# A change to a kernel

A Trainium2 kernel in raw Bass. Each change is traced through the code before it is run; then its result is given, and at the end why.

## The inputs

From the reference program:

~~~python
kernel_name = 'mk_conv_attn_hybrid_d2_conv_nhwc512_r4_eaf68a'
~~~

The reference program's inputs, by name, type and shape:

~~~text
x: float32 [16, 16, 16, 128]
L0_conv_w_qkv: float32 [1536, 128]
L0_conv_pos_embedding: float32 [15, 15]
L0_conv_w_out: float32 [128, 512]
L0_conv_b_out: float32 [128]
L1_attn_w_qkv: float32 [128, 384]
L1_attn_b_qkv: float32 [384]
L1_attn_w_out: float32 [128, 128]
L1_attn_b_out: float32 [128]
L1_ffn_router_w: float32 [8, 128]
L1_ffn_router_b: float32 [8]
L1_ffn_fc1_w: float32 [8, 512, 128]
L1_ffn_fc1_b: float32 [8, 512]
L1_ffn_fc2_w: float32 [8, 128, 256]
L1_ffn_fc2_b: float32 [8, 128]
~~~

## The kernel

This version passes the check below. Parts that the changes do not touch are left out, as marked.

~~~python
import numpy as np
import concourse.bass as bass
from concourse import mybir
from contextlib import ExitStack
B, C = 16, 128
TOK = 256
NTOK = B * TOK
H0, D0 = 16, 32
NCH = H0 * D0 // 128
WIN = 64
NWIN = TOK // WIN
H1, D1 = 8, 16
PAD1 = 32
QK1 = 2 * C
W1COLS = 2 * QK1 + H1 * PAD1
E, HID, TOPK = 8, 256, 2
NFC = E * HID // 128
TS = 256
NS = TS // 128
REGION = NTOK
NULL_ROW = E * REGION
NT = (TOPK * NTOK - E) // TS + E
ROW = C + 2
WT = 4 * 128 + 2 * C + 5
STG = 4
XB = 6
YB = 3
GRP = 512
NGRP = NTOK // GRP
MAXT = NTOK // TS
PBUFS = 4
AU, BU = 4, 8
GU = 10
QUAD = 4
PTBUFS = 6
SCALE0 = D0 ** -0.5
SCALE1 = C ** -0.5
EPS = 1e-5
C0_DMAS, C1_DMAS, F_DMAS = (2 + NCH) * 16, 22 * 16, 16
GN_FIRST = B // 4
class Image:
    def __init__(self, j, half, par):
        self.j, self.half, self.par = j, half, par
    def cols(self, width):
        return slice(self.j * width, (self.j + 1) * width)
def wait(eng, sem, value):
    if value <= 0:
        return
    eng.wait_ge(sem, value)
def chunk_use(n):
    return n + n // NCH
def value_use(pr):
    return (NCH + 1) * pr + NCH
def steps_back(J, prev, n, back):
    k = n - back
    if k >= 0:
        return [] if J is None else [(J, k)]
    return [] if prev is None else [(prev, k + BU)]
def four_heads(J, prev, n):
    return [(x, k - QUAD + 1) for x, k in steps_back(J, prev, n, 3)] if n % QUAD == 2 else []
def turned(J, prev, n):
    if n % 2:
        return []
    u = n // 2 - 1
    return [(x, u % AU) for x in ((J if u >= 0 else prev),) if x is not None]
def applied(J, prev, n):
    return turned(J, prev, n - 1) if n % 2 else []
def collected(J, prev, n):
    if n % 2:
        return []
    return applied(J, prev, n - 1) if n else ([] if prev is None else [(prev, 2)])
def values_made(G, A, n):
    if n % NCH:
        return []
    return [(x, (n // NCH - 1) % 2) for x in ((G if n else A),) if x is not None]
def hybrid_kernel(nc, x_tok, x_ch, w0, wo0, bo0, pos, mask, ident_d, gmat_d, sel_d, iota_d,
                  w1, bq1, bk1, bv1, wo1, bo1, rw, rb, f1, f1b, f2, f2b, out):
    f32, f32r, u32 = mybir.dt.float32, mybir.dt.float32r, mybir.dt.uint32
    ALU, ACT, AX = mybir.AluOpType, mybir.ActivationFunctionType, mybir.AxisListType
    ctx = ExitStack()
    with ctx:
        def sb(name, shape, dt=f32):
            return ctx.enter_context(nc.sbuf_tensor(name, shape, dt))
        def sem(name):
            return ctx.enter_context(nc.semaphore(name))
        def sem2(name):
            return [sem(f"{name}{p}") for p in range(2)]
        ident = sb("ident", [128, 128])
        t2f = sb("t2f", [C, TOK])
        gmat = t2f[:, 0:128]
        masks = t2f[:, 128:256].rearrange("p (r x y) -> p r x y", r=2, x=8)
        posr = sb("posr", [128, 8, 8])
        bias0 = sb("bias0", [128, 2, 8, 8])
        half = sb("half", [128, B])
        wo0s = sb("wo0s", [128, NCH, C])
        bo0s = sb("bo0s", [128, 2, C])
        wo1s = sb("wo1s", [128, 2, C])
        bo1s = sb("bo1s", [128, 2, C])
        bq1s = sb("bq1s", [C, 2])
        bq1x = sb("bq1x", [C, 2])
        bk1s = sb("bk1s", [C, 2])
        is_low = sb("is_low", [128, 1])
        bq1l = sb("bq1l", [C, 2])
        bv1s = sb("bv1s", [128, 2])
        rws = sb("rws", [C, E])
        rbs = sb("rbs", [128, 2, E])
# ... lines 107 to 113 left out
        spare = sb("spare", [128, NT, NS])
        ones = sb("ones", [128, 128])
        later = sb("later", [128, 128])
        laterf = sb("laterf", [128, 128], mybir.dt.int32)
        ebase = sb("ebase", [128, E])
# ... lines 119 to 128 left out
        both = sb("both", [128, 2, 2, E])
# ... lines 130 to 138 left out
        with ExitStack() as first:
            def sf(name, shape):
                return first.enter_context(nc.sbuf_tensor(name, shape, f32))
# ... lines 142 to 149 left out
        def sa_(name, shape, dt=f32):
            return attention.enter_context(nc.sbuf_tensor(name, shape, dt))
        w0h = sa_("w0h", [C, 2 * NCH * 128], f32r)
        w0l = sa_("w0l", [C, 2 * NCH * 128], f32r)
        wvh = sa_("wvh", [C, H0 * D0], f32r)
# ... lines 155 to 216 left out
        slots = nc.dram_tensor("slots", (NULL_ROW + TS, ROW), f32).ap()
        ysl = nc.dram_tensor("ysl", (TOPK * NTOK + NT * TS, C), f32).ap()
        def bank(name):
            return ctx.enter_context(nc.psum_tensor(name, [128, 512], f32))
        pG, pM, pSA, pSB, pTA, pTB, pOA, pOB = (bank(n) for n in ("pG", "pM", "pSA", "pSB", "pTA", "pTB", "pOA", "pOB"))
        d_x = [sem(f"d_x{n}") for n in range(4)]
        d_c0 = sem("d_c0")
# ... lines 224 to 228 left out
        z_half, z_kv, z_low = sem("z_half"), sem2("z_kv"), sem("z_low")
        c_w0h, c_w0l, c_wvh, c_wvl, c_w1s, c_w1h, c_w1l, c_bq, c_bias = (
            sem(n) for n in ("c_w0h", "c_w0l", "c_wvh", "c_wvl", "c_w1s", "c_w1h", "c_w1l", "c_bq", "c_bias"))
        gn_st, gn_ag, gn_sq, gn_e2, gn_mm, gn_cp, gn_q, gn_v, gn_eps, gn_pow = (
            sem(n) for n in ("gn_st", "gn_ag", "gn_sq", "gn_e2", "gn_mm", "gn_cp", "gn_q", "gn_v", "gn_eps", "gn_pow"))
        x_c, x_s, x_h, x_l = sem("x_c"), sem("x_s"), sem("x_h"), sem("x_l")
        g_mm, g_ev = sem("g_mm"), sem("g_ev")
        sa_mm, sa_add, sa_max, sa_sub, sa_exp, sa_sum, sa_rcp, sa_nrm = (
            sem(n) for n in ("sa_mm", "sa_add", "sa_max", "sa_sub", "sa_exp", "sa_sum", "sa_rcp", "sa_nrm"))
        ta_mm, ta_ev, oa_mm, oa_ev = (sem(n) for n in ("ta_mm", "ta_ev", "oa_mm", "oa_ev"))
        sb_mm, sb_max, sb_exp, sb_rcp, sb_nrm = (sem(n) for n in ("sb_mm", "sb_max", "sb_exp", "sb_rcp", "sb_nrm"))
        tb_mm, tb_ev, ob_mm, ob_ev = (sem(n) for n in ("tb_mm", "tb_ev", "ob_mm", "ob_ev"))
# ... lines 241 to 271 left out
        LAGS = (2, 1, 0, -1, -2, -3, -4, -5)
        def peeled(i):
            return [Image(i + lag, (i + lag) // 2, (i + lag) % 2) if 0 <= i + lag < B else None for lag in LAGS]
        def pipeline(iteration, after=None):
            for i in range(-2, B + 5):
                iteration(*peeled(i))
                if after is not None:
                    after(i)
        def draining(A, M, Bm):
            if A is None and M is not None and M.j == B - 1:
                return 0
            return 1 if M is None and Bm is not None else None
        def rows_landed(eng):
            for b in range(YB):
                eng.wait_ge(y_dma[b], 16 * NS * ((NT - 1 - b) // YB + 1))
        def projection(J, use):
            return pM if J.j < 2 and use % 2 else pG
        def projection_read(J, use):
            return J.j * GU + use - (1 if J.j < 2 else 0)
        GN_PARTS = (range(0, GN_FIRST), range(GN_FIRST, B))
        block = ctx.enter_context(nc.Block())
        @block.sync
        def _(sp):
# ... lines 295 to 322 left out
            def iteration(X, G, A, M, Bm, R, L, K):
                if A is not None:
                    wait(sp, m_t, A.j - 1)
                if A is not None:
                    sp.dma_start(xt[:, A.par, :, :],
                                 xt_v[:, A.j:A.j + 1, :, :].rearrange("p b s c -> p (b s) c"))\
                      .then_inc(xt_dma[A.par], 16)
                if L is not None:
                    wait(sp, z_slot[L.par], L.half * 16)
                    sp.dma_start(slots_v[:, L.j:L.j + 1, :].rearrange("e b n -> e (b n)"),
                                 zeros_d.partition_broadcast(E)).then_inc(z_slot[L.par], 16)
                if R is not None:
                    sp.wait_ge(r_t, R.j + 1)
                    sp.dma_start(res2[:, R.cols(TOK)], t2[:, :, :].rearrange("p s c -> p (s c)")).then_inc(res_dma, 16)
            def after(i):
                if i == B:
                    sp.wait_ge(sa_mm, B * AU)
                    sp.wait_ge(oa_mm, B * AU)
                    sp.dma_start(fw[:, :, 0:4 * 128], f1.rearrange("p (e k) -> p e k", e=E)).then_inc(d_fw, 16)
                    sp.dma_start(fw[:, :, 4 * 128:4 * 128 + 2 * C], f2.rearrange("p (e k) -> p e k", e=E)).then_inc(d_fw, 16)
                    sp.dma_start(fw[:, :, WT - 5:WT - 1], f1b.rearrange("p (e k) -> p e k", e=E)).then_inc(d_fw, 16)
                    sp.dma_start(fw[:, :, WT - 1], f2b.rearrange("e c -> c e"), allow_slow_non_contiguous=True)\
                      .then_inc(d_fw, 16)
            pipeline(iteration, after)
# ... lines 347 to 367 left out
        def _(pool):
            pool.memset(half[:, :], -0.5).then_inc(z_half, 1)
            pool.wait_ge(z_half, 1)
            pool.memset(v0[:, 0, :, :, :, :, :], 0.0).then_inc(z_kv[0], 1)
            pool.memset(ones[:, :], 1.0).then_inc(z_pool, 1)
            def group_roots(part):
                t = slice(GN_PARTS[part].start, GN_PARTS[part].stop)
                pool.wait_ge(gn_eps, part + 1)
                pool.tensor_tensor(grs[:, t], gsq[:, t], half[:, t], ALU.pow).then_inc(gn_pow, 1)
                pool.wait_ge(gn_pow, part + 1)
            group_roots(0)
            def iteration(X, G, A, M, Bm, R, L, K):
                if X is not None and X.j == GN_FIRST:
                    group_roots(1)
                if X is not None and X.j == 1:
# ... lines 383 to 387 left out
                    pool.iota(ebase[:, :], [[REGION, E]], base=0, channel_multiplier=0,
                              allow_small_or_imprecise_dtypes=True).then_inc(z_pool, 1)
                    pool.iota(step_n[:, :], [[TS, MAXT]], base=0, channel_multiplier=0, allow_small_or_imprecise_dtypes=True)
                    pool.iota(tile_n[:, :], [[1, NT]], base=0, channel_multiplier=0, allow_small_or_imprecise_dtypes=True)
                    pool.iota(row_n[:, :], [[128, NS]], base=0, channel_multiplier=1, allow_small_or_imprecise_dtypes=True)
                    pool.iota(spare[:, :, :], [[TS, NT], [128, NS]], base=TOPK * NTOK, channel_multiplier=1,
                              allow_small_or_imprecise_dtypes=True)
                    pool.iota(upto[:, :, :], [[1, E], [-1, E]], base=0, channel_multiplier=0,
                              allow_small_or_imprecise_dtypes=True).then_inc(z_pool, 1)
                for n in range(8):
                    if n == 0 and M is not None:
# ... lines 399 to 423 left out
                    if n == 6 and K is not None:
# ... lines 425 to 427 left out
                        pool.wait_ge(q_slot, K.j + 1)
                    if n == (7 if Bm is not None else 4) and L is not None:
                        if L.j == 0:
                            pool.wait_ge(z_pool, 4)
# ... lines 432 to 454 left out
                    if X is not None and n == 4:
                        pool.wait_ge(x_h, X.j + 1)
                        pool.tensor_tensor(xnl[:, X.par, :], xns[:, :], xnh[:, X.par, :].bitcast(f32),
                                           ALU.subtract).then_inc(x_l, 1)
                    if n == (7 if Bm is not None else 4) and L is not None:
                        for k in range(2):
                            pool.tensor_copy(rec[:, L.par, :, k, 0:C], tn2[:, L.par, :, :])
# ... lines 462 to 481 left out
        def _(a):
# ... lines 483 to 485 left out
            a.wait_ge(d_w0, 16)
            a.activation(w0h[:, :], w0s, ACT.Copy).then_inc(c_w0h, 1)
            a.wait_ge(d_wv, 16)
            a.activation(wvh[:, :], wvs, ACT.Copy).then_inc(c_wvh, 1)
            def iteration(X, G, A, M, Bm, R, L, K):
                def keys_or_queries(n):
                    a.wait_ge(g_mm, G.j * GU + (chunk_use(n) + 1))
                    if n < NCH:
                        wait(a, sa_mm, (G.j - 1) * AU)
                        a.activation(k0[:, G.par, n, :], projection(G, chunk_use(n))[:, 0:TOK], ACT.Copy).then_inc(g_ev, 1)
                    else:
                        wait(a, sa_mm, (G.j - 1) * AU)
                        if G.j < 2:
                            a.wait_ge((c_wvl, c_w1l)[G.j], 1)
                        a.activation(q0[:, G.par, n - NCH, :], projection(G, chunk_use(n))[:, 0:TOK], ACT.Copy,
                                     scale=SCALE0).then_inc(g_ev, 1)
                for n in range(8):
                    if Bm is not None and n == 0:
# ... lines 504 to 507 left out
                    if R is not None and n == 3:
                        a.wait_ge(ob_mm, R.j * BU + BU)
                        wait(a, r_o, R.j)
                        for g in range(2):
                            last = a.activation(o1[:, g, :], pOB[:, g * TOK:(g + 1) * TOK], ACT.Identity,
                                                bias=bv1s[:, g:g + 1])
                        last.then_inc(ob_ev, 1)
# ... lines 515 to 526 left out
                    for J, pr in values_made(G, A, n):
                        a.wait_ge(g_mm, J.j * GU + (value_use(pr) + 1))
                        if J.j < 2:
                            a.wait_ge(z_kv[J.j], 1)
                        wait(a, oa_mm, (J.j - 1) * AU)
                        for w in range(2):
                            for half_ in range(2):
                                last = a.activation(
                                    v0[WIN * half_:WIN * half_ + WIN, J.par, 2 * pr + w, :, :, half_, :],
                                    projection(J, value_use(pr))[WIN * w:WIN * w + WIN, :]
                                    .rearrange("p (j b r d) -> p j b r d", j=2, b=2, d=D0)[:, :, half_, :, :], ACT.Copy)
                        last.then_inc(g_ev, 1)
                    if M is not None and n == 7:
                        a.wait_ge(m_q, M.j + 1)
# ... lines 541 to 565 left out
                    if Bm is not None:
# ... lines 567 to 570 left out
                        for qc in range(2):
                            last = a.activation(pb[:, b, qc, :], (pSB, pSA)[n % 2][:, qc * TOK:(qc + 1) * TOK], ACT.Exp,
                                                bias=mxb[:, b, qc:qc + 1], accum_out=smb[:, b, qc:qc + 1])
                        last.then_inc(sb_exp, 1)
                    if X is not None and n == 3:
                        wait(a, g_mm, (X.j - 1) * GU)
                        a.wait_ge(x_s, X.j + 1)
                        a.activation(xnh[:, X.par, :], xns[:, :], ACT.Copy).then_inc(x_h, 1)
# ... lines 579 to 585 left out
                    for J, u in turned(A, M, n):
                        wait(a, ta_mm, J.j * AU + (u + 1))
                        wait(a, oa_mm, J.j * AU + (u - 1))
                        a.activation(pta[:, u % 2, :], pTA[:, :], ACT.Copy).then_inc(ta_ev, 1)
            def after(i):
                if i == -1:
# ... lines 592 to 608 left out
            def weights(t):
                if t >= STG:
                    a.wait_ge(y_ev, t - STG + 1)
                e = a.value_load(t_exp[0:1, t:t + 1], min_val=0, max_val=E - 1)
                a.activation(ws[:, t % STG, :], fw[:, bass.ds(e, 1), :].rearrange("p a k -> p (a k)"), ACT.Copy)\
                 .then_inc(e_w, 1)
            def gate(t):
                a.wait_ge(e_w, t + 1)
                a.wait_ge(e_h1, t + 1)
                wait(a, e_gat, t - 1)
                for c in range(2):
                    last = a.activation(sil[:, t % 2, c, :], (pSA, pSB)[t % 2][:, c * TS:(c + 1) * TS], ACT.Silu,
                                        bias=ws[:, t % STG, WT - 5 + c:WT - 4 + c])
                last.then_inc(e_sil, 1)
            def evict(t):
                a.wait_ge(e_y, t + 1)
                wait(a, y_T, t - 1)
                a.activation(yt[:, t % 2, :], (pOB, pOA)[t % 2][:, 0:TS], ACT.Identity,
                             bias=ws[:, t % STG, WT - 1:WT]).then_inc(y_ev, 1)
            weights(0)
# ... lines 629 to 640 left out
        def _(v):
# ... lines 642 to 656 left out
            def group_variance(images, part):
                t = slice(images.start, images.stop)
                v.wait_ge(gn_mm, part)
                v.tensor_copy(gsum[:, t, :], pOB[:, 2 * t.start:2 * t.stop].rearrange("p (b t) -> p b t", t=2))\
                 .then_inc(gn_cp, 1)
                v.wait_ge(gn_cp, part)
                v.tensor_tensor(gsq[:, t], gsum[:, t, 0], gsum[:, t, 0], ALU.mult).then_inc(gn_q, 1)
                v.wait_ge(gn_q, part)
                v.tensor_tensor(gsq[:, t], gsum[:, t, 1], gsq[:, t], ALU.subtract).then_inc(gn_v, 1)
                v.wait_ge(gn_v, part)
                v.tensor_scalar(gsq[:, t], gsq[:, t], EPS, None, ALU.add).then_inc(gn_eps, 1)
            statistics(GN_PARTS[0], 1)
            group_variance(GN_PARTS[0], 1)
            v.wait_ge(c_w0h, 1)
            v.tensor_tensor(w0l[:, :], w0s, w0h[:, :].bitcast(f32), ALU.subtract).then_inc(c_w0l, 1)
            v.wait_ge(c_wvh, 1)
            v.tensor_tensor(wvl[:, :], wvs, wvh[:, :].bitcast(f32), ALU.subtract).then_inc(c_wvl, 1)
# ... lines 674 to 680 left out
            v.wait_ge(z_pool, 3)
            v.tensor_scalar(later[:, :], laterf[:, :], 0.0, None, ALU.is_gt).then_inc(z_later, 1)
            def iteration(X, G, A, M, Bm, R, L, K):
                def reciprocal_b(n):
                    b = n % PBUFS
                    v.wait_ge(sb_exp, Bm.j * BU + (n + 1))
                    wait(v, sb_nrm, Bm.j * BU + (n + 1 - PBUFS))
                    v.reciprocal(rcb[:, b, :], smb[:, b, :]).then_inc(sb_rcp, 1)
                for n in range(8):
# ... lines 690 to 779 left out
                    if Bm is not None:
                        bank, b1 = (pSB, pSA)[n % 2], n % PBUFS
                        v.wait_ge(sb_mm, Bm.j * BU + (n + 1))
                        v.tensor_reduce(mxb[:, b1, :], bank[:, :].rearrange("p (a k) -> p a k", a=2), AX.X, ALU.max,
                                        negate=True).then_inc(sb_max, 1)
                    if M is not None and n == 3:
                        for s in range(2):
# ... lines 787 to 790 left out
                    if A is not None and n % 4 == 0:
                        if A.j == 0 and n == 0:
                            v.wait_ge(c_bias, 1)
                        for u, bank in ((n // 2, pSA), (n // 2 + 1, pTA)):
                            v.wait_ge(sa_mm, A.j * AU + (u + 1))
                            wait(v, ta_mm, (A.j - 1) * AU + (u + 1))
                            v.tensor_tensor(pa[:, u, :, :].rearrange("p (r c) k -> p r c k", r=2),
                                            bank[:, :].rearrange("p (r c k) -> p r c k", r=2, c=NCH),
                                            bias0[:, :, :, :].rearrange("p r x y -> p r (x y)").unsqueeze(2)
                                            .to_broadcast([128, 2, NCH, WIN]), ALU.add).then_inc(sa_add, 1)
                    if M is not None and n == 4:
                        wait(v, m_T, M.j)
# ... lines 803 to 814 left out
                    if A is not None and n % 2 == 0:
                        u = n // 2
                        b = u % 2
                        v.wait_ge(sa_add, A.j * AU + (u + 1))
                        v.tensor_reduce(mxa[:, b, :], pa[:, u, :, :], AX.X, ALU.max).then_inc(sa_max, 1)
                    if Bm is not None and n % 2 == 0:
# ... lines 821 to 854 left out
            def after(i):
                if i == -1:
                    v.wait_ge(c_w1h, 1)
                    v.tensor_tensor(w1l[:, :], w1p[:, :], w1h[:, :].bitcast(f32), ALU.subtract).then_inc(c_w1l, 1)
                    group_variance(GN_PARTS[1], 2)
                    v.wait_ge(d_c0, C0_DMAS)
                    v.tensor_reduce(is_low[:, :], ident[:, :].rearrange("p (r t d) -> p t r d", t=2, d=D1)[:, 1, :, :],
                                    AX.XY, ALU.add).then_inc(z_low, 1)
                    v.wait_ge(z_low, 1)
                    v.wait_ge(c_bq, 1)
                    v.tensor_tensor(bq1l[:, :], bq1x[:, :], is_low[:, :].to_broadcast([C, 2]), ALU.mult).then_inc(z_low, 1)
# ... lines 866 to 901 left out
            v.wait_ge(t_chain, 12)
            v.tensor_scalar(t_row[:, :], first_row[:, :], float(NULL_ROW), None, ALU.min).then_inc(t_drow, 1)
            def use_of_tiles():
                v.tensor_tensor(own[:, :, :], iota[:, :].unsqueeze(1).to_broadcast([128, NT, E]),
                                of_e[:, :].unsqueeze(2).to_broadcast([128, NT, E]), ALU.is_equal).then_inc(t_chain, 1)
                v.wait_ge(t_chain, 13)
                v.tensor_tensor(ownn[:, :, :], own[:, :, :], cnt[:, :].unsqueeze(1).to_broadcast([128, NT, E]),
                                ALU.mult).then_inc(t_chain, 1)
                v.wait_ge(t_chain, 14)
                v.tensor_reduce(left[:, :], ownn[:, :, :], AX.X, ALU.add).then_inc(t_chain, 1)
                v.wait_ge(t_chain, 15)
                v.tensor_tensor(left[:, :], left[:, :], within[:, :], ALU.subtract).then_inc(t_chain, 1)
                v.wait_ge(t_chain, 16)
                v.tensor_tensor(valid[:, :, :], left[:, :].unsqueeze(2).to_broadcast([128, NT, NS]),
                                row_n[:, :].unsqueeze(1).to_broadcast([128, NT, NS]), ALU.is_gt).then_inc(t_chain, 1)
                v.wait_ge(t_chain, 17)
                v.tensor_tensor(unused[:, :, :], valid[:, :, :], spare[:, :, :],
                                ALU.mult).then_inc(t_chain, 1)
                v.wait_ge(t_chain, 18)
                v.tensor_tensor(unused[:, :, :], spare[:, :, :], unused[:, :, :],
                                ALU.subtract).then_inc(t_valid, 1)
            def tokens(t):
                v.wait_ge(e_xT, t + 1)
                wait(v, e_h2, t - 1)
                v.tensor_copy(xs[:, t % 2, :], pG[:, 0:TS]).then_inc(e_x, 1)
            def gated(t):
                v.wait_ge(e_h2, t + 1)
                v.wait_ge(e_sil, t + 1)
                wait(v, e_y, t - 1)
                for c in range(2):
                    last = v.scalar_tensor_tensor(act[:, t % 2, c, :], (pTA, pTB)[t % 2][:, c * TS:(c + 1) * TS],
                                                  ws[:, t % STG, WT - 3 + c:WT - 2 + c], sil[:, t % 2, c, :],
                                                  ALU.add, ALU.mult)
                last.then_inc(e_gat, 1)
            def rows_out(t):
                v.wait_ge(x_dma[t % XB], 16 * (t // XB + 1))
                wait(v, y_dma[t % YB], 16 * NS * (t // YB))
                wait(v, e_dst, 2 * t)
                v.tensor_tensor(dsf[:, :], xt2[:, t % XB, :, C + 1].bitcast(u32), valid[:, t, :], ALU.mult)\
                 .then_inc(e_dst, 1)
                v.wait_ge(e_dst, 2 * t + 1)
                v.tensor_tensor(dst[:, t % YB, :], dsf[:, :], unused[:, t, :], ALU.add).then_inc(e_dst, 1)
            def weighted(t):
                v.wait_ge(y_T, t + 1)
                v.tensor_tensor(yo[:, t % YB, :, :], pM[:, 0:TS].rearrange("p (s c) -> p s c", s=NS),
                                xt2[:, t % XB, :, C:C + 1].to_broadcast([128, NS, C]), ALU.mult).then_inc(y_w, 1)
            v.wait_ge(t_dexp, 1)
            tokens(0)
            use_of_tiles()
            v.wait_ge(t_valid, 1)
            for t in range(NT + 2):
                if t + 1 < NT:
                    tokens(t + 1)
                if 0 <= t - 2:
                    rows_out(t - 2)
                if t < NT:
                    gated(t)
                if 0 <= t - 2:
                    weighted(t - 2)
            for g in range(NGRP):
                if g == 0:
                    v.wait_ge(res_dma, 16 * B)
                v.wait_ge(y_in[g // 2], 64)
                v.tensor_tensor(yc[:, 0, g, :], yc[:, 0, g, :], res2[:, g * GRP:(g + 1) * GRP], ALU.add).then_inc(o_one, 1)
        @block.tensor
        def _(pe):
            def split_product(out_, wh, wl, xh, xl):
                pe.matmul(out_, wh, xh, start=True, stop=False)
                pe.matmul(out_, wl, xh, start=False, stop=False)
                return pe.matmul(out_, wh, xl, start=False, stop=True)
            def group_means(part):
                images = GN_PARTS[part]
                pe.wait_ge(gn_e2, part + 1)
                pe.matmul(pOB[:, 2 * images.start:2 * images.stop], gmat,
                          gmv[:, images.start:images.stop, :].rearrange("p b t -> p (b t)"),
                          start=True, stop=True).then_inc(gn_mm, 1)
            pe.wait_ge(d_gm, 16)
            group_means(0)
            def iteration(X, G, A, M, Bm, R, L, K):
                def keys_or_queries(n):
                    if n == 0:
                        pe.wait_ge(x_l, G.j + 1)
                        if G.j == 0:
                            pe.wait_ge(c_w0l, 1)
                        if G.j == 1:
                            pe.wait_ge(gn_cp, 1)
                            group_means(1)
                    wait(pe, g_ev, projection_read(G, chunk_use(n)))
                    c = NCH + n if n < NCH else n - NCH
                    split_product(projection(G, chunk_use(n))[:, 0:TOK], w0h[:, c * 128:(c + 1) * 128], w0l[:, c * 128:(c + 1) * 128],
                                  xnh[:, G.par, :], xnl[:, G.par, :]).then_inc(g_mm, 1)
                for n in range(8):
                    if Bm is not None:
                        if n == 0:
                            pe.wait_ge(m_qlo, Bm.j + 1)
                        wait(pe, sb_exp, Bm.j * BU + (n - 1))
                        if A is not None and n % 2 == 1:
                            pe.wait_ge(sa_add, A.j * AU + (n // 2 + 1))
                        r, g = PAD1 * (n % 4), n // 4
                        for qc in range(2):
                            for part in range(2):
                                mm = pe.matmul((pSB, pSA)[n % 2][:, qc * TOK:(qc + 1) * TOK],
                                               q1[r:r + PAD1, Bm.par, g, qc * 128:(qc + 1) * 128],
                                               k1[r:r + PAD1, Bm.par, part, g, :],
                                               start=(part == 0), stop=(part == 1))
                        mm.then_inc(sb_mm, 1)
                    if A is not None and n % 4 == 0:
                        u = n // 2
                        if u == 0:
                            pe.wait_ge(g_ev, A.j * GU + (chunk_use(2 * NCH - 1) + 1))
                        wait(pe, sa_add, A.j * AU + u)
                        wait(pe, ta_ev, A.j * AU + u - 1)
                        if Bm is not None:
                            wait(pe, sb_exp, Bm.j * BU + n)
                        for pr in range(2):
                            for c in range(NCH):
                                for r, bank in ((u, pSA), (u + 1, pTA)):
                                    for w in range(2):
                                        t = 128 * pr + WIN * w
                                        mm = pe.matmul(bank[WIN * w:WIN * w + WIN, (pr * NCH + c) * WIN:(pr * NCH + c + 1) * WIN],
                                                       q0[D0 * r:D0 * r + D0, A.par, c, t:t + WIN],
                                                       k0[D0 * r:D0 * r + D0, A.par, c, t:t + WIN], start=True, stop=True)
                                    if pr == 1 and c == NCH - 1:
                                        mm.then_inc(sa_mm, 1)
                    if G is not None and n % 2 == 1:
                        keys_or_queries(n)
                    for J, k in steps_back(Bm, R, n, 2):
                        wait(pe, sb_nrm, J.j * BU + (k + 1))
                        wait(pe, tb_ev, J.j * BU + k)
                        for kc in range(2):
                            for qc in range(2):
                                mm = pe.transpose(pTB[:, kc * TOK + qc * 128:kc * TOK + (qc + 1) * 128],
                                                  pb[:, k % PBUFS, qc, kc * 128:(kc + 1) * 128], ident[:, :])
                        mm.then_inc(tb_mm, 1)
                    if G is not None and n % 2 == 0:
                        keys_or_queries(n)
                    for J, k in four_heads(Bm, R, n):
                        wait(pe, tb_ev, J.j * BU + (k + QUAD))
                        if k == 0:
                            if J.j == 0:
                                pe.wait_ge(gn_cp, 2)
                                pe.wait_ge(d_c0, C0_DMAS)
                            wait(pe, ob_ev, J.j)
                            wait(pe, m_vev, J.j + 1)
                        for kc in range(2):
                            for h in range(k, k + QUAD):
                                r, g = D1 * 2 * (h % 4), h // 4
                                mm = pe.matmul(pOB[r:r + PAD1, g * TOK:(g + 1) * TOK],
                                               v1[:, J.par, kc, h * PAD1:(h + 1) * PAD1], ptb[:, (J.j * BU + h) % PTBUFS, kc, :],
                                               start=(kc == 0), stop=(kc == 1))
                                if kc == 1:
                                    mm.then_inc(ob_mm, 1)
                    if R is not None and n == 4:
                        pe.wait_ge(ob_ev, R.j + 1)
                        if A is not None:
                            pe.wait_ge(oa_ev, A.j * AU + 1)
                        else:
                            pe.wait_ge(oa_ev, B * AU)
                            pe.wait_ge(r_f, R.j)
                        for s in range(2):
                            for g in range(2):
                                mm = pe.matmul(pOA[:, s * C:(s + 1) * C], o1[:, g, s * 128:(s + 1) * 128],
                                               wo1s[:, g, :], start=(g == 0), stop=(g == 1))
                        mm.then_inc(r_o, 1)
                    if M is not None and n in (5, 6):
                        if n == 5:
                            pe.wait_ge(m_lo, M.j + 1)
                            if M.j == 0:
                                pe.wait_ge(c_w1l, 1)
                        else:
                            pe.wait_ge(m_klo, M.j + 1)
                        for g in range(2):
                            c = (QK1 if n == 5 else 0) + g * 128
                            mm = split_product(pM[:, g * TOK:(g + 1) * TOK], w1h[:, c:c + 128], w1l[:, c:c + 128],
                                               t1h[:, :], t1l[:, :])
                        mm.then_inc(m_k if n == 5 else m_q, 1)
                    for J, u in applied(A, M, n):
                        if u == 0:
                            pe.wait_ge(g_ev, J.j * GU + GU)
                        wait(pe, ta_ev, J.j * AU + (u + 1))
                        wait(pe, oa_ev, J.j * AU + u)
                        if R is not None and n == 5:
                            pe.wait_ge(r_t, R.j + 1)
                        if R is not None and n == 7:
                            pe.wait_ge(r_f, R.j + 1)
                        for w in range(NWIN):
                            for jj in range(2):
                                t = (w // 2 * 2 + jj) * 128 + w % 2 * WIN
                                mm = pe.matmul(pOA[WIN * jj:WIN * jj + WIN, w * WIN:(w + 1) * WIN],
                                               v0[:, J.par, w, jj, u, :, :].rearrange("p a d -> p (a d)"),
                                               pta[:, u % 2, t:t + WIN], start=True, stop=True)
                        mm.then_inc(oa_mm, 1)
                    if M is not None and n == 2:
                        pe.wait_ge(oa_ev, M.j * AU + AU)
                        if L is not None:
                            pe.wait_ge(r_lgev, L.j + 1)
                        else:
                            wait(pe, m_vev, M.j)
                        if K is not None:
                            pe.wait_ge(q_place, K.j + 1)
                        for s in range(2):
                            for c in range(NCH):
                                mm = pe.matmul(pM[:, s * C:(s + 1) * C], o0[:, c, s * 128:(s + 1) * 128],
                                               wo0s[:, c, :], start=(c == 0), stop=(c == NCH - 1))
                        mm.then_inc(m_o, 1)
                    for J, u in turned(A, M, n):
                        wait(pe, sa_nrm, J.j * AU + (u + 1))
                        wait(pe, ta_ev, J.j * AU + u)
                        if A is not None and n % 4 == 0:
                            pe.wait_ge(sa_add, A.j * AU + n // 2 + 2)
                        for jj in range(4):
                            mm = pe.transpose(pTA[:, jj * 128:(jj + 1) * 128],
                                              pa[:, u, 2 * jj:2 * jj + 2, :].rearrange("p h k -> p (h k)"),
                                              ident[:, :])
                        mm.then_inc(ta_mm, 1)
                    if M is not None and n == 4:
                        pe.wait_ge(m_tn, M.j + 1)
                        for s in range(2):
                            mm = pe.transpose(pM[:, s * 128:(s + 1) * 128], tn1[:, s, :], ident[:, :])
                        mm.then_inc(m_T, 1)
                    if R is not None and n == 6:
                        pe.wait_ge(r_tn, R.j + 1)
                        if A is not None:
                            pe.wait_ge(oa_ev, A.j * AU + 2)
                        for s in range(2):
                            mm = pe.transpose(pOA[:, s * 128:(s + 1) * 128], tn2[:, R.par, s, :], ident[:, :])
                        mm.then_inc(r_T, 1)
                    if M is not None and n == 7:
                        pe.wait_ge(m_qlo, M.j + 1)
                        for s in range(2):
                            mm = split_product(pM[:, s * TOK:(s + 1) * TOK], t1h[:, s * 128:(s + 1) * 128],
                                               t1l[:, s * 128:(s + 1) * 128], w1h[:, 2 * QK1:], w1l[:, 2 * QK1:])
                        mm.then_inc(m_v, 1)
                    if G is not None and n % NCH == NCH - 1:
                        pr = n // NCH
                        if G.j == 0:
                            pe.wait_ge(c_wvl, 1)
                        pe.wait_ge(g_ev, projection_read(G, value_use(pr)))
                        split_product(projection(G, value_use(pr))[:, :], xnh[:, G.par, pr * 128:(pr + 1) * 128],
                                      xnl[:, G.par, pr * 128:(pr + 1) * 128], wvh[:, :], wvl[:, :]).then_inc(g_mm, 1)
                    if L is not None and n == 1:
                        pe.wait_ge(r_f, L.j + 1)
                        if Bm is not None:
                            pe.wait_ge(m_vev, Bm.j + 1)
                        else:
                            wait(pe, r_lgev, L.j)
                            wait(pe, r_f, L.j + 1)
                        for s in range(2):
                            mm = pe.matmul(pM[:, s * E:(s + 1) * E], t2f[:, s * 128:(s + 1) * 128], rws[:, :],
                                           start=True, stop=True)
                        mm.then_inc(r_lg, 1)
                    if K is not None and n == 1:
                        pe.wait_ge(q_a1, K.j + 1)
                        if L is None:
                            wait(pe, q_place, K.j)
                            pe.wait_ge(r_lgev, B)
                        if K.j == 0:
                            pe.wait_ge(z_pool, 1)
                            pe.wait_ge(z_later, 1)
                        pe.matmul(pM[:, 2 * E:4 * E], later[:, :], both[:, K.par, :, :].rearrange("p s e -> p (s e)"),
                                  start=True, stop=False)
                        pe.matmul(pM[:, 2 * E:4 * E], ones[:, :], ahead[:, :, :].rearrange("p s e -> p (s e)"),
                                  start=False, stop=True).then_inc(q_pos, 1)
            pipeline(iteration)
            pe.wait_ge(t_tot, 1)
            pe.wait_ge(q_place, B)
            pe.matmul(pM[:, 0:E], ones[:, :], total[:, :], start=True, stop=True).then_inc(t_mm, 1)
            def turn_tokens(t):
                pe.wait_ge(x_dma[t % XB], 16 * (t // XB + 1))
                wait(pe, e_x, t)
                for n in range(NS):
                    mm = pe.transpose(pG[:, n * 128:(n + 1) * 128], xt2[:, t % XB, n, 0:C], ident[:, :])
                mm.then_inc(e_xT, 1)
            def hidden(t, first_piece, bank, done):
                for c in range(2):
                    w = slice((first_piece + c) * 128, (first_piece + c + 1) * 128)
                    mm = pe.matmul(bank[:, c * TS:(c + 1) * TS], ws[:, t % STG, w], xs[:, t % 2, :],
                                   start=True, stop=True)
                mm.then_inc(done, 1)
            def projected(t):
                y = (pOB, pOA)[t % 2]
                pe.wait_ge(e_gat, t + 1)
                wait(pe, y_ev, t - 1)
                for c in range(2):
                    w = slice(4 * 128 + c * C, 4 * 128 + (c + 1) * C)
                    mm = pe.matmul(y[:, 0:TS], ws[:, t % STG, w], act[:, t % 2, c, :], start=(c == 0), stop=(c == 1))
                mm.then_inc(e_y, 1)
            def turn_rows(t):
                pe.wait_ge(y_ev, t + 1)
                if t == 0:
                    pe.wait_ge(t_cnt, 1)
                wait(pe, y_w, t)
                for n in range(NS):
                    mm = pe.transpose(pM[:, n * 128:(n + 1) * 128], yt[:, t % 2, n * 128:(n + 1) * 128], ident[:, :])
                mm.then_inc(y_T, 1)
            turn_tokens(0)
            for t in range(NT + 2):
                if t < NT:
                    pe.wait_ge(e_w, t + 1)
                    pe.wait_ge(e_x, t + 1)
                    wait(pe, e_sil, t - 1)
                    hidden(t, 0, (pSA, pSB)[t % 2], e_h1)
                    wait(pe, e_gat, t - 1)
                    hidden(t, 2, (pTA, pTB)[t % 2], e_h2)
                if t + 1 < NT:
                    turn_tokens(t + 1)
                if 0 <= t - 1 < NT:
                    projected(t - 1)
                if 0 <= t - 2:
                    turn_rows(t - 2)
def kernel(x, L0_conv_w_qkv, L0_conv_pos_embedding, L0_conv_w_out, L0_conv_b_out, L1_attn_w_qkv, L1_attn_b_qkv,
           L1_attn_w_out, L1_attn_b_out, L1_ffn_router_w, L1_ffn_router_b, L1_ffn_fc1_w, L1_ffn_fc1_b,
           L1_ffn_fc2_w, L1_ffn_fc2_b):
    import concourse.bacc as bacc
    from concourse.bass_utils import run_bass_kernel_spmd
    def host(a):
        return np.asarray(a)
    xr = np.roll(host(x), (-4, -4), axis=(1, 2))
    xw = xr.reshape(B, 2, 8, 2, 8, C).transpose(0, 1, 3, 2, 4, 5).reshape(NTOK, C)
    q = np.arange(WIN)
    ul = (q[:, None] >= 32) != (q[None, :] >= 32)
    lr = (q[:, None] % 8 >= 4) != (q[None, :] % 8 >= 4)
    mask = np.zeros((128, 2, WIN), np.float32)
    mask[WIN:, 0][lr] = -1e30
    mask[:WIN, 1][ul] = -1e30
    mask[WIN:, 1][ul | lr] = -1e30
    eye = np.eye(128, dtype=np.float32)
    gmat = np.kron(np.eye(32), np.full((4, 4), 0.25)).astype(np.float32)
    sel = np.zeros((128, E, 128), np.float32)
    for e in range(E):
        sel[[e, 32 + e], e, :] = 1.0
    iota = np.tile(np.arange(E, dtype=np.float32), (128, 1))
    def padded(a):
        a = a.reshape((H1, D1) + a.shape[1:])
        return np.concatenate([a, np.zeros_like(a)], axis=1).reshape((H1 * PAD1,) + a.shape[2:])
    w1 = host(L1_attn_w_qkv)
    bq = host(L1_attn_b_qkv)
    def twice(a):
        a = a.reshape(a.shape[:-1] + (2, 1, 64))
        return np.concatenate([a, a], axis=-2).reshape(a.shape[:-3] + (QK1,))
    arrays = {
        "x_tok": xw,
        "x_ch": xw.T,
        "w0": host(L0_conv_w_qkv).T,
        "wo0": host(L0_conv_w_out).T,
        "bo0": np.stack([host(L0_conv_b_out)] * 2),
        "pos": host(L0_conv_pos_embedding)[:, ::-1],
        "mask": mask.reshape(128, 2 * WIN),
        "ident": eye,
        "gmat": gmat,
        "sel": sel.reshape(128, E * 128),
        "iota": iota,
        "w1": np.concatenate([twice(w1[:, :C]), twice(w1[:, C:2 * C]), padded(w1[:, 2 * C:].T).T], axis=1),
        "bq1": twice(bq[0:C]).reshape(2, C).T,
        "bk1": twice(bq[C:2 * C]).reshape(2, C).T,
        "bv1": padded(bq[2 * C:]).reshape(2, 128).T,
        "wo1": padded(host(L1_attn_w_out)),
        "bo1": np.stack([host(L1_attn_b_out)] * 2),
        "rw": host(L1_ffn_router_w).T,
        "rb": np.stack([host(L1_ffn_router_b)] * 2),
        "f1": host(L1_ffn_fc1_w).reshape(2 * NFC * 128, C).T,
        "f1b": host(L1_ffn_fc1_b).reshape(2 * NFC, 128).T,
        "f2": host(L1_ffn_fc2_w).reshape(E, C, 2, 128).transpose(3, 0, 2, 1).reshape(128, NFC * C),
        "f2b": host(L1_ffn_fc2_b),
    }
    arrays = {n + "_dram": np.ascontiguousarray(a) for n, a in arrays.items()}
    nc = bacc.Bacc("TRN2", target_bir_lowering=False, num_devices=1)
    args = [nc.dram_tensor(n, a.shape, mybir.dt.from_np(a.dtype), kind="ExternalInput").ap()
            for n, a in arrays.items()]
    out = nc.dram_tensor("out_dram", (NTOK, C), mybir.dt.float32, kind="ExternalOutput").ap()
# ... lines 1272 to 1276 left out
~~~

## The check

Each version is built for the chip and then run in the instruction-level simulator with its race detector on. The run must end, and the outputs must be finite and agree with the reference within bounds. A version can fail by a data race, a semaphore race, a deadlock, NaN or inf, wrong values, a read of memory that it has not written, or a refusal by the build. The simulator fills memory that was never written with NaN and refuses most reads of bytes that still belong to an earlier tile.

## Change 1, to the kernel above

~~~diff
--- before.py
+++ after.py
@@ -33,6 +33,8 @@
 GU = 10
 QUAD = 4
 PTBUFS = 6
+GATHER_AWAKE = 32
+AWAKE = 3
 SCALE0 = D0 ** -0.5
 SCALE1 = C ** -0.5
 EPS = 1e-5
@@ -969,6 +971,9 @@
                 pe.matmul(out_, wh, xh, start=True, stop=False)
                 pe.matmul(out_, wl, xh, start=False, stop=False)
                 return pe.matmul(out_, wh, xl, start=False, stop=True)
+            def keep_awake(bank, count):
+                for _ in range(count):
+                    pe.matmul(bank[:, :], w0h[:, 0:128], w0h[:, 0:512], start=True, stop=True)
             def group_means(part):
                 images = GN_PARTS[part]
                 pe.wait_ge(gn_e2, part + 1)
@@ -980,6 +985,9 @@
             def iteration(X, G, A, M, Bm, R, L, K):
                 def keys_or_queries(n):
                     if n == 0:
+                        if G.j == 0:
+                            pe.wait_ge(c_w0h, 1)
+                            keep_awake(pSB, 6)
                         pe.wait_ge(x_l, G.j + 1)
                         if G.j == 0:
                             pe.wait_ge(c_w0l, 1)
@@ -991,6 +999,18 @@
                     split_product(projection(G, chunk_use(n))[:, 0:TOK], w0h[:, c * 128:(c + 1) * 128], w0l[:, c * 128:(c + 1) * 128],
                                   xnh[:, G.par, :], xnl[:, G.par, :]).then_inc(g_mm, 1)
                 for n in range(8):
+                    if A is not None and M is not None and Bm is None:
+                        keep_awake(pSB, 1)
+                    if Bm is not None and A is not None and n % 4 == 0:
+                        wait(pe, sa_add, A.j * AU + n // 2)
+                        wait(pe, ta_ev, A.j * AU + n // 2 - 1)
+                        keep_awake(pTA, AWAKE)
+                    if G is None and Bm is not None and M is not None:
+                        if n == 0 and A is not None:
+                            pe.wait_ge(g_ev, B * GU - 2)
+                        keep_awake(pG, 2)
+                    elif A is None and R is not None:
+                        keep_awake(pG, 4)
                     if Bm is not None:
                         if n == 0:
                             pe.wait_ge(m_qlo, Bm.j + 1)
@@ -1105,6 +1125,8 @@
                                                wo0s[:, c, :], start=(c == 0), stop=(c == NCH - 1))
                         mm.then_inc(m_o, 1)
                     for J, u in turned(A, M, n):
+                        if J.j == 0:
+                            keep_awake(pSB, 12 if u == 0 else 2)
                         wait(pe, sa_nrm, J.j * AU + (u + 1))
                         wait(pe, ta_ev, J.j * AU + u)
                         if A is not None and n % 4 == 0:
@@ -1194,6 +1216,8 @@
                 for n in range(NS):
                     mm = pe.transpose(pM[:, n * 128:(n + 1) * 128], yt[:, t % 2, n * 128:(n + 1) * 128], ident[:, :])
                 mm.then_inc(y_T, 1)
+            for _ in range(GATHER_AWAKE):
+                pe.matmul(pOB[:, 0:128], ones[:, :], later[:, :], start=True, stop=True)
             turn_tokens(0)
             for t in range(NT + 2):
                 if t < NT:
~~~

### Trace

1. Hunks in order.
 - Constants `GATHER_AWAKE = 32`, `AWAKE = 3`.
 - `keep_awake(bank, count)`: matmuls of `w0h[:, 0:128]` by `w0h[:, 0:512]` into all 512 columns of a bank, with no semaphore increment.
 - In `keys_or_queries(0)` for G.j == 0: a wait on `c_w0h`, then 6 matmuls into pSB.
 - At the head of the `n` loop: pSB x1 when A and M are present and Bm is None. pTA x3 when Bm and A are present and n is 0 or 4, after waits on `sa_add` and `ta_ev`. pG x2 when G is None and Bm and M are present, with `pe.wait_ge(g_ev, B * GU - 2)` at n == 0 if A exists. Otherwise pG x4 when A is None and R is present.
 - In `turned`, for J.j == 0: pSB x12 or x2.
 - After the pipeline: 32 matmuls of `ones` by `later` into `pOB[:, 0:128]`.

2. Are the operands legal? `w0h` is [128, 2*4*128] = [128, 1024] f32r, so both slices lie inside it. The output is 512 fp32 = 2 KiB, one bank, the limit the Trainium skill's PSUM page sets for one matmul. Both operands are f32r, as in `split_product`. `w0h` is written by `a.activation(w0h[:, :], w0s, ACT.Copy).then_inc(c_w0h, 1)`, and the first use follows `pe.wait_ge(c_w0h, 1)`. Later uses come after it on the PE queue. Legal and initialised.

3. When is each image present? `pipeline` runs i = -2..20, with X=i+2, G=i+1, A=i, M=i-1, Bm=i-2, R=i-3, L=i-4, K=i-5, each valid in 0..15.

4. Does the early pSB filler touch live data? It runs at i=-1 (G.j == 0), at i=0 (`turned`, J=A=0, n=2,4,6), and at i=1 (J=M=0, n=0, plus the A/M/no-Bm line at every n). The printed users of pSB are the Bm products with their `tensor_reduce` and `ACT.Exp`, first at i=2, and the expert phase after the pipeline. No printed read of pSB happens by i=1, and the first real product uses `start=(part == 0)`, which overwrites. Harmless on the printed lines.

5. Does the pTA filler overwrite something unread? It runs for i=2..15.
 - First trip, i=2, n=0: the waits are `sa_add` >= 8 and `ta_ev` >= 7. pTA last held the transpose of image 1, u=2 (i=1, n=6), whose copy raises `ta_ev` to 4+3 = 7. All score adds of image 1 are in the 8.
 - i=2, n=4: `sa_add` >= 10 and `ta_ev` >= 9. Since n=0, pTA has held scores u=1 (add number 10), the transpose of image 1 u=3 (copy 8) and of image 2 u=0 (copy 9). All covered.
 - i=15 gives 60/59 and 62/61, the same pattern.
 Every prior reader is finished before the filler, and the real scores follow it in PE order.

6. Could those earlier waits deadlock? At n=4 they now precede Bm's product n=4. Copy 4A+1 is issued by ScalarE in its step n=2, after `ta_mm` 4A+1 from PE step n=2. The adds 4A+1 and 4A+2 sit in VectorE step n=0. The printed producers need only PE work from n <= 2, which is already queued. Parts of those iterations are left out. No cycle appears in the printed lines.

7. Is pG free when its filler starts? The first branch needs G None with Bm and M present: i=15 and i=16. At i=15, n=0 the wait is `g_ev` >= 16*10 - 2 = 158. For image 15, `projection` returns pG for every use. The uses are chunks 0-3 → 0..3, value pr 0 → 4, chunks 4-7 → 5..8, value pr 1 → 9. Each eviction increments `g_ev` by 1, so image 15 takes it from 150 to 160, and 158 means only uses 0..7 have been read.

8. Does another wait supply the last two? At i=14, n=7, G=15, PE issues chunk 7 (use 8) after `g_ev` >= 158. At the end of that step comes `pe.wait_ge(g_ev, projection_read(G, value_use(pr)))` = 150+9 = 159, then the 512-column value product (use 9) into pG. So use 8 has been read before PE enters i=15. The new wait for 158 is already met and blocks nothing. Use 9 remains.

9. When is use 9 read? `values_made(G, A, n)` at n=0 returns A with pr = (0//4 - 1) % 2 = 1. ScalarE therefore reads it in its i=15, n=0 step: `a.wait_ge(g_mm, 160)`, `wait(a, oa_mm, 56)`, four activations from `projection(J, value_use(pr))` = pG into `v0`, and then the increment to 160.

10. What lies on PE between the write of use 9 and the filler? At i=15, n=0: the pTA block, waiting for `sa_add` >= 60 and `ta_ev` >= 59, then the 158 wait, then two pG matmuls. Copy 59 is image 14, u=2, made in ScalarE's i=14, n=6 step, before the use-9 read on that queue. `sa_add` comes from VectorE at i=14, n=4. Neither implies the four activations are done. The first PE wait that does is `pe.wait_ge(g_ev, J.j * GU + GU)` = 160, in `applied` with u == 0 at n=3 of i=15. The filler precedes it at n=0, 1, 2 and 3 (the head of the loop).

11. So the filler's full-bank writes, with `start=True`, are unordered against ScalarE's reads of the same pG bank. The activations can start only after `g_mm` 160, which the use-9 product itself raises, and PE moves straight on. The PSUM page says a TensorE write and a ScalarE read of one bank and quadrant at once is a collision, and that matmul writes land in issue order, so the value projection could also be replaced by weight products. No printed line orders the pair.

12. The remaining pG filler. At i=16, A is None, so no wait is needed once `g_ev` 160 has been seen at i=15, n=3. The `elif` fires at i=17 and 18, where pG has no pending reader. However, `w0h` belongs to the `attention` stack, and SP loads `fw` after `sa_mm` and `oa_mm` reach 64, during i=16. Whether `fw` shares bytes with `w0h` lies in left-out lines and is not decided here.

13. The pOB filler after the pipeline. The last ScalarE read of pOB, R=15, is covered by `pe.wait_ge(ob_ev, R.j + 1)` = 16 at i=18, n=4. `ones` and `later` were waited for through `z_pool` and `z_later`. `projected(0)` starts afresh. This one is ordered.

14. Forecast: the pSB, pTA and pOB fillers close. The pG filler at i=15 waits for 158 where 160 is needed to cover the last value eviction, and the conflict is unordered on every schedule. The race detector should report a PE write against a ScalarE read of pG. Wrong values in `v0` of image 15 would be the consequence behind it.

Verdict before the run: it fails with a data race (chance of passing: 4 in 100).

### Result

The version failed with a data race.

~~~text
PsumBankConflict: PSUM bank conflict (core 0): Activation READ(pG) and the earlier PE WRITE(pG) both use PSUM bank 0, partitions 0-31, and nothing orders them: the earlier instruction is PE instruction #3795 and engine Activation is only synchronized with PE instructions through #3790.
Prior Instruction I-14069 :  PE Matmult out=[dt.float32@pG_set:[[512, 128], [1, 512]]] in=[dt.float32r@w0h_set:[[1024, 128], [1, 512]], dt.float32r@w0h_set:[[1024, 128], [1, 128]]] start_tensor_calc=True stop_tensor_calc=True tile_size=(128, 128) tile_position=(0, 0) 
Current Instruction I-4400 : ACT Activation wait:S[oa_mm]>=56 out=[dt.float32@v0_set+3072:[[4096, 64], [64, 8], [1, 32]]] in=[dt.float32@pG_set:[[512, 64], [256, 2], [1, 128]], 0, 1, 0] func=ActivationFunctionType.Copy 
  F
~~~

## Trying a fix

Steps 7 to 11 found it: PE #3795 is the pG filler, and the `oa_mm>=56` Activation reads image 15's use 9, synchronized only through PE #3790. `B * GU - 2`, or 158, omits that read; the wait needs 160. The message is cut after `F`.

~~~diff
--- before.py
+++ after.py
@@ -1008,5 +1008,5 @@
                     if G is None and Bm is not None and M is not None:
                         if n == 0 and A is not None:
-                            pe.wait_ge(g_ev, B * GU - 2)
+                            pe.wait_ge(g_ev, B * GU)
                         keep_awake(pG, 2)
                     elif A is None and R is not None:
~~~

`g_ev` 160 comes after all four activations that read use 9, so it orders every pG filler. The new risk is deadlock, since PE now stops before `Bm`'s product. ScalarE's printed waits, `g_mm` 160 and `oa_mm` 56, need only PE work of i=14 or before. Earlier iterations await the same eviction at n=0, though after that product. The left-out ScalarE lines and the `fw` placement remain smaller risks. Chance of passing: 92 in 100.

The patched version passed the check.

The run confirms that 160 orders the four reads before each pG filler, with no deadlock in the simulator; the patched version was not run on a chip. The patch cures the fault and keeps every filler. It gives up overlap: at i=15, `Bm`'s product waits for these reads too. "Earlier iterations await the same eviction" holds for i=1 to 14 only: at i=0, `projection_read` gives 9. At i=1, `Bm` is None, so "after that product" holds for i=2 to 14.

## Why change 1 failed

The deciding rule comes from the Trainium skill's PSUM page: a matmul write and a ScalarE read of one bank and quadrant must be ordered. Before the change, PE's next pG write after use 9 was `turn_tokens(0)`, behind the 160 wait at i=15, n=3.

A chip could be harmed too (not run): the page gives a collision error and wrong reads, and matmul writes landing in issue order could replace the projection.

The trace in hindsight. Steps 7 to 9 and 11 decided it: 158 against 160, and the pair they name is the one reported.

Step 10 is false in "The first PE wait that does is" the 160 in `applied` at n=3. At n=1, `applied` gives image 14, u=3 and waits `ta_ev` >= 14*4+4 = 60. ScalarE issues copy 60 at the end of its i=15, n=0 step, after the four reads on its strict FIFO queue. Hence "at n=0, 1, 2 and 3" is too wide: at most the fillers at n=0 and n=1 were exposed. Whether the `sa_nrm` wait in `turned` at n=0 already covers the one at n=1 lies in left-out lines.

Step 6 relied partly on left-out lines, and step 12 left `fw` against `w0h` open. The patched version keeps the pTA waits and the late `w0h` reads, so the simulator found neither a deadlock nor a race there.

To carry over. When filler matmuls are added to a PSUM bank, count the evictions of that bank and check that some wait ahead of the first filler covers the last read, directly or through a later event, here `g_ev` at `B * GU` = 160. A wait that an earlier PE wait has already met orders nothing new.
